# A change to a kernel

A Trainium2 kernel in raw Bass. Each change is traced through the code before it is run; then its result is given, and at the end why.

## The inputs

The reference program's inputs, by name, type and shape:

~~~text
L0_attn_x: float32 [8, 512, 128]
L0_attn_q_proj_weight: float32 [128, 128]
L0_attn_k_proj_weight: float32 [128, 128]
L0_attn_v_proj_weight: float32 [128, 128]
L0_attn_o_proj_weight: float32 [128, 128]
L0_ffn_router_w: float32 [64, 128]
L0_ffn_e_bias: float32 [64]
L0_ffn_Wg: float32 [64, 128, 64]
L0_ffn_Wu: float32 [64, 128, 64]
L0_ffn_Wd: float32 [64, 64, 128]
L0_ffn_SWg: float32 [128, 128]
L0_ffn_SWu: float32 [128, 128]
L0_ffn_SWd: float32 [128, 128]
~~~

## The kernel

This version passes the check below.

~~~python
import math
from contextlib import ExitStack
import concourse.bass as bass
from concourse import mybir
F32 = mybir.dt.float32
F32R = mybir.dt.float32r
BF16 = mybir.dt.bfloat16
ALU = mybir.AluOpType
ACT = mybir.ActivationFunctionType
AX_X = mybir.AxisListType.X
P = 128
B, S, D = 8, 512, 128
NH, C = 16, 8
NT = S // P
E, I = 64, 64
PAIRS = E * I // P
SHARED = 0
UNITS = PAIRS + 1
NG = 8
GE = E // NG
TK_STEPS = 20
CONSTS = 5
TOPG, TOPK = 4, 8
ROUTE_SCALE = 2.5
EPS = 1e-5
HG = 4
GROUPS = NH // HG
SPLIT_BY_DVE = 3
CHUNKS = 5
PARTS = 3
QK_ROWS = PARTS * PARTS * C
STACK = 96
VW = C + 1
VPAD = NH * VW + 32 - VW
BIG = 3.0e38
FOUND = 1.0e38
HEAD_COLS = 1280
KB_AT = (0, 512, 1024, 896)
ST_PARTS = ((0,), (1, 3), (2,))
MX_PARTS = ((0, 1), (2,), (3,))
def attention_places(max_at, st_at, pace, proj_at, stack_at, tail_at, tk_pace):
    out = [(proj_at - 3.4, "ld", 0), (proj_at, "q", 0), (proj_at + 1, "k", 0), (proj_at + 2, "v", 0),
           (tail_at - 4, "ldtok", 0)]
    for step in range(2):
        out += [(proj_at + 0.5 + 0.4 * step, "qsplit", step),
                (proj_at + 1.5 + 0.4 * step, "ksplit", step)]
    for g in range(GROUPS):
        last = HG * (g + 1) * pace
        out += [(stack_at[g] + 0.02, "rs", g),
                (max_at + last + 0.42 * pace, "mT", g),
                (st_at + last + 0.1 * pace, "pv", g), (st_at + last + 0.42 * pace, "ot", g),
                (st_at + last + 0.54 * pace, "on", g)]
        for step in range(4):
            out.append((max_at + last + (0.12 * step - 0.12) * pace, "mn", 4 * g + step))
    for h in range(NH):
        for part, off in enumerate((0.05, 0.33, 0.55)):
            out.append((max_at + (h + off) * pace, "mx", 3 * h + part))
        for part, off in enumerate((0.2, 0.45, 0.7)):
            out.append((st_at + (h + off) * pace, "st", 3 * h + part))
        out.append((st_at + (h + 0.72) * pace, "mask", h))
    for after_tail, kind, i in ((0.1, "attT", 0), (1.1, "oproj", 0), (1.4, "ln", 0), (1.6, "ln", 1),
                                (1.8, "ln", 2), (2.15, "x1", 0), (2.8, "x1T", 0), (3.7, "router", 0)):
        out.append((tail_at + after_tail, kind, i))
    for step in range(TK_STEPS):
        out.append((tail_at + 4.1 + tk_pace * step, "tk", step))
    out.append((tail_at + 4.3 + tk_pace * TK_STEPS, "coefT", 0))
    return out
STEADY = attention_places(-54, -43, 2, -60, (-57, -56.8, -51.9, -43.9), -10, 0.23)
PACKED = {0: attention_places(5, 12, 1, 0, (2.1, 2.2, 2.3, 2.4), 29, 0.15),
          1: attention_places(23, 31, 1, 14, (19, 23, 24.1, 28.1), 60, 0.15)}
BEYOND = 2.5
def moe_places():
    out = []
    for u in range(UNITS):
        out += [(u, "g", u), (u + 0.25, "u", u), (u + 0.3, "a", u), (u + 0.55, "b", u),
                (u + 2.2, "d", u)]
        if u != SHARED:
            out.append((u + 0.6, "h", u))
    for j in range(PAIRS // 2):
        out.append((2 * j - 1.35 if j else -0.7, "c", j))
    out += [(UNITS + 1.25, "fin", 0), (UNITS + 1.7, "finT", 0), (UNITS + 1.8, "ln", 3),
            (UNITS + 2.1, "ln", 4), (UNITS + 2.4, "ln", 5), (UNITS + 2.8, "finx", 0)]
    return out
def order(first_step, last_step, batches):
    out = []
    for n in batches:
        for at, kind, i in STEADY:
            if first_step <= math.floor(n + (at - BEYOND) / UNITS) <= last_step:
                out.append((n * UNITS + at, kind, n, i))
        if first_step <= n <= last_step:
            out += [(n * UNITS + at, kind, n, i) for at, kind, i in moe_places()]
    return [(kind, n, i) for _, kind, n, i in sorted(out, key=lambda x: x[0])]
def prologue_order():
    here = set(order(-2, -1, range(B)))
    out = [(at, kind, n, i) for n in PACKED for at, kind, i in PACKED[n] if (kind, n, i) in here]
    assert len(out) == len(here)
    out += [(at, "wld", 0, j) for j, at in enumerate((-3, -2.9, 2.0, 2.41, 2.42))]
    out += [(at, "chunk", 0, j) for j, at in enumerate((2.21, 2.22, 2.23, 4, 5))]
    return [(kind, n, i) for _, kind, n, i in sorted(out, key=lambda x: x[0])]
BANK_SM = ("q", "k", "v", "mx", "mT")
BANK_O = ("pv", "ot", "attT", "oproj", "x1T", "router", "coefT", "finT")
LN = ("oproj", "finT")
class Segment:
    def __init__(self, tasks):
        self.tasks = tasks
        self.numbers = {}
        for kinds in (BANK_SM, BANK_O, LN, ("q", "k")) + tuple((k,) for k in {t[0] for t in tasks}):
            here = [t for t in tasks if t[0] in kinds]
            self.numbers[kinds] = {t: n + 1 for n, t in enumerate(here)}
    def nth(self, kinds, task):
        return self.numbers.get(kinds, {}).get(task, 0)
    def total(self, kinds):
        return len(self.numbers.get(kinds, {}))
def build(nc, x, xT, wqT, wkT, wvT, woT, rwT, bias, Wg, Wu, Wd, SWgu, SWd, ident, causal, out):
    x_tok = x.rearrange("(b t p) d -> b p t d", t=NT, p=P)
    out_tok = out.rearrange("(b t p) d -> b p t d", t=NT, p=P)
    q_rows_dram = nc.dram_tensor("q_rows_dram", [PARTS, PARTS, C, NH, S], BF16).ap()
    k_rows_dram = nc.dram_tensor("k_rows_dram", [PARTS, PARTS, C, NH, S], BF16).ap()
    coef_dram = nc.dram_tensor("coef_dram", [2, E, S], F32).ap()
    PRO = Segment(prologue_order())
    BODY = Segment(order(0, 1, range(B)))
    EPI = Segment(order(6, 7, range(B)))
    BODY_RUNS = (B - 2) // 2
    with ExitStack() as ctx:
        def sb(name, shape, dt=F32):
            return ctx.enter_context(nc.sbuf_tensor(name, shape, dt))
        def bank(name):
            return ctx.enter_context(nc.psum_tensor(name, [P, 512], F32))
        sems = []
        def sem(name):
            s = ctx.enter_context(nc.semaphore(name))
            sems.append(s)
            return s
        wg_hi, wg_lo = sb("wg_hi", [P, E * I], F32R), sb("wg_lo", [P, E * I], F32R)
        wu_hi, wu_lo = sb("wu_hi", [P, E * I], F32R), sb("wu_lo", [P, E * I], F32R)
        wd_sb = sb("wd_sb", [P, PAIRS * D])
        sgu_hi, sgu_lo = sb("sgu_hi", [P, 2 * P], F32R), sb("sgu_lo", [P, 2 * P], F32R)
        sd_sb = sb("sd_sb", [P, D])
        wq_sb, wk_sb, wv_sb, wo_sb = (sb(f"w{n}_sb", [P, D]) for n in "qkvo")
        rw_sb = sb("rw_sb", [P, E])
        bias_sb = sb("bias_sb", [P, E])
        id_sb = sb("id_sb", [P, P])
        id_bf = sb("id_bf", [P, P], BF16)
        causal_sb = sb("causal_sb", [P, S], BF16)
        half_power = sb("half_power", [P, NT])
        xT_sb = sb("xT_sb", [P, S])
        xtok_sb = sb("xtok_sb", [P, NT, D])
        qk_parts = sb("qk_parts", [P, 2, PARTS, S], BF16)
        rest = sb("rest", [P, S])
        q_stack = sb("q_stack", [STACK, NH, S], BF16)
        k_stack = sb("k_stack", [STACK, NH, S], BF16)
        v_sb = sb("v_sb", [P, 2, NT, VPAD])
        max_out = sb("max_out", [P, 2, S], BF16)
        row_max = sb("row_max", [P, 2, HG, NT])
        max_rest = sb("max_rest", [P, HG * NT])
        max_parts = sb("max_parts", [P, PARTS, HG * NT], BF16)
        max_rows = sb("max_rows", [PARTS * HG * NT, P], BF16)
        probs = sb("probs", [P, HG, HEAD_COLS])
        ev = sb("ev", [P, S])
        rden = sb("rden", [P, NT, HG])
        att = sb("att", [P, NT, D])
        y = sb("y", [P, NT, D])
        stats = sb("stats", [P, NT, 6])
        mv = sb("mv", [P, NT, 2])
        var_eps = sb("var_eps", [P, NT])
        rstd = sb("rstd", [P, NT])
        x1 = sb("x1", [P, 2, NT, D])
        x1T = sb("x1T", [P, S])
        th = sb("th", [P, NT, E])
        sfc = sb("sfc", [P, NT * E])
        pair_hi = sb("pair_hi", [P, NT * NG * 4])
        pair_lo = sb("pair_lo", [P, NT * NG * 4])
        quad_a = sb("quad_a", [P, NT * NG * 2])
        quad_b = sb("quad_b", [P, NT * NG * 2])
        gs = sb("gs", [P, NT, NG + TOPG])
        g_top = sb("g_top", [P, NT, 8])
        g_keep = sb("g_keep", [P, NT, 8])
        g_found = sb("g_found", [P, NT, NG + TOPG])
        merge_tmp = sb("merge_tmp", [P, NT * NG * 2])
        g_mask = sb("g_mask", [P, NT, NG])
        e_top = sb("e_top", [P, NT, 8])
        chosen = sb("chosen", [P, NT, E])
        w_sum = sb("w_sum", [P, NT])
        coef_T = sb("coef_T", [E, 2, S])
        x1_hi, x1_lo = sb("x1_hi", [P, 2, S], F32R), sb("x1_lo", [P, 2, S], F32R)
        hid = sb("hid", [P, 3, S])
        coef_b = sb("coef_b", [P, 2, 2, S])
        ffn_T = sb("ffn_T", [P, S])
        out_sb = sb("out_sb", [P, NT, D])
        acc, pg, pu, ob = bank("acc"), bank("pg"), bank("pu"), bank("ob")
        sm_bank = bank("sm0"), bank("sm1")
        st_bank = bank("st0"), bank("st1")
        x_in = sem("x_in")
        xtok_in = sem("xtok_in")
        sm_full, sm_free = sem("sm_full"), sem("sm_free")
        ob_full, ob_free = sem("ob_full"), sem("ob_free")
        part1_done = sem("part1_done")
        parts_done = sem("parts_done")
        parts_stored = sem("parts_stored")
        stacked = [sem(f"stacked{g}") for g in range(GROUPS)]
        maxparts_done = sem("maxparts_done")
        maxrows_in = [sem(f"maxrows_in{g}") for g in range(GROUPS)]
        st_full, exp_done = sem("st_full"), sem("exp_done")
        probs_ready = sem("probs_ready")
        var_done, rstd_done, x1_done = sem("var_done"), sem("rstd_done"), sem("x1_done")
        x1hi_done, coef_done = sem("x1hi_done"), sem("coef_done")
        coef_stored = sem("coef_stored")
        c_in = [sem(f"c_in{j}") for j in range(2)]
        g_full, u_full, d_full = sem("g_full"), sem("u_full"), sem("d_full")
        tanh_done, a_done, b_done = sem("tanh_done"), sem("a_done"), sem("b_done")
        h_done = sem("h_done")
        acc_free = sem("acc_free")
        out_ready, out_stored = sem("out_ready"), sem("out_stored")
        dve_step = sem("dve_step")
        wqkv_in = sem("wqkv_in")
        w_in = sem("w_in")
        id_in = sem("id_in")
        split_in = [sem(f"split_in{j}") for j in range(CHUNKS)]
        hi_done = sem("hi_done")
        lo_done = sem("lo_done")
        waiting_free = sem("waiting_free")
        zero_done = sem("zero_done")
        const_done = sem("const_done")
        seg_done = ctx.enter_context(nc.semaphore("seg_done"))
        seg_go = ctx.enter_context(nc.semaphore("seg_go"))
        seg_ack = ctx.enter_context(nc.semaphore("seg_ack"))
        wide = E * I // 2
        waiting = probs[:, :, :].rearrange("p h c -> p (h c)")
        chunks = [(SWgu, sgu_hi[:, :], sgu_lo[:, :], hid[:, 0, 0:2 * P])]
        for cols, place in ((slice(0, wide), waiting), (slice(wide, 2 * wide), wd_sb)):
            chunks += [(Wg[:, cols], wg_hi[:, cols], wg_lo[:, cols], place[:, 0:wide]),
                       (Wu[:, cols], wu_hi[:, cols], wu_lo[:, cols], place[:, wide:2 * wide])]
        assert len(chunks) == CHUNKS
        small = [(wo_sb, woT), (rw_sb, rwT), (bias_sb, bias.unsqueeze(0).to_broadcast([P, E])), (sd_sb, SWd)]
        block = ctx.enter_context(nc.Block())
        def after(eng, seg, s, kinds, task, per=1):
            n = seg.nth(kinds, task)
            if n:
                eng.wait_ge(s, n * per)
        def bank_free(eng, seg, s, kinds, task, banks=1):
            n = seg.nth(kinds, task) - banks
            if n > 0:
                eng.wait_ge(s, n)
        def sm_of(seg, task):
            return sm_bank[seg.nth(BANK_SM, task) % 2]
        def group_nth(seg, kind, n, g):
            return sum(t[0] == kind and t[2] == g and t[1] <= n for t in seg.tasks)
        def end_segment(eng):
            eng.drain().then_inc(seg_done, 1)
            eng.wait_ge(seg_go, 1)
            eng.sem_inc(seg_ack, 1)
        def run(eng, tasks_of, last_too=False):
            tasks_of(PRO, 0)
            end_segment(eng)
            with eng.Fori(0, BODY_RUNS) as i:
                tasks_of(BODY, i * 2)
                end_segment(eng)
            tasks_of(EPI, 0)
        @block.sync
        def _(sp):
            for dst, src in ((wq_sb, wqT), (wk_sb, wkT), (wv_sb, wvT)):
                sp.dma_start(dst[:, :], src).then_inc(wqkv_in, 16)
            def tasks(seg, base):
                for kind, n, i in seg.tasks:
                    task = (kind, n, i)
                    par = n % 2
                    if kind == "wld":
                        sp.dma_start(chunks[i][3], chunks[i][0]).then_inc(split_in[i], 16)
                    if kind == "ld":
                        after(sp, seg, sm_full, BANK_SM, ("v", n - 1, 0))
                        sp.dma_start(xT_sb[:, :], xT[base + n]).then_inc(x_in, 16)
                    if kind == "ldtok":
                        after(sp, seg, ob_free, BANK_O, ("oproj", n - 1, 0))
                        sp.dma_start(xtok_sb[:, :, :], x_tok[base + n]).then_inc(xtok_in, 16)
                    if kind == "q" and seg is PRO and n == 0:
                        sp.dma_start(id_sb[:, :], ident).then_inc(id_in, 16)
                        sp.dma_start(hid[:, 2, :], causal).then_inc(id_in, 16)
                    if kind == "rs" and seg is PRO and (n, i) == (0, 0):
                        for dst, src in small:
                            sp.dma_start(dst[:, :], src).then_inc(w_in, 16)
                    if kind == "mT" and seg is PRO and (n, i) == (0, 1):
                        sp.wait_ge(lo_done, CHUNKS - SPLIT_BY_DVE)
                        sp.dma_start(wd_sb[:, :], Wd).then_inc(w_in, 16)
                    if kind in ("qsplit", "ksplit") and i == 1:
                        kind = kind[0]
                        after(sp, seg, parts_done, ("q", "k"), (kind, n, 0))
                        for g in range(GROUPS):
                            if seg.nth(("rs",), ("rs", n - 1, g)):
                                sp.wait_ge(stacked[g], 16 * 2 * group_nth(seg, "rs", n - 1, g))
                        for p in range(PARTS):
                            dst = q_rows_dram[p] if kind == "q" else k_rows_dram[:, p]
                            sp.dma_start(dst.rearrange("o c h t -> (c h) o t"),
                                         qk_parts[:, kind == "k", p, :].unsqueeze(1).to_broadcast([P, PARTS, S]))\
                                .then_inc(parts_stored, 16)
                    if kind == "rs" and seg is PRO and (n, i) == (0, 0):
                        sp.wait_ge(zero_done, 2)
                        sp.wait_ge(const_done, 1)
                    if kind == "rs":
                        after(sp, seg, parts_stored, ("q", "k"), ("k", n, 0), 16 * PARTS)
                        after(sp, seg, st_full, ("st",), ("st", n - 1, 3 * (HG * i + HG) - 1))
                        hs = slice(HG * i, HG * i + HG)
                        for stack, dram in ((q_stack, q_rows_dram), (k_stack, k_rows_dram)):
                            sp.dma_start(stack[0:QK_ROWS, hs, :], dram[:, :, :, hs].rearrange("a b c h t -> (a b c) h t"))\
                                .then_inc(stacked[i], 16)
                    if kind == "mT":
                        after(sp, seg, sm_free, BANK_SM, (kind, n, i))
                        dst = q_stack[QK_ROWS:QK_ROWS + PARTS, HG * i:HG * i + HG, :]
                        sp.dma_start(dst.rearrange("p h (t q) -> p (h t) q", q=P), max_rows[:, :])\
                            .then_inc(maxrows_in[i], 16)
                    if kind == "coefT":
                        after(sp, seg, ob_free, BANK_O, task)
                        sp.dma_start(coef_dram[par], coef_T[:, par, :]).then_inc(coef_stored, 16)
                    if kind == "c":
                        after(sp, seg, coef_stored, ("coefT",), ("coefT", n, 0), 16)
                        before = ("h", n, 2 * i - 2) if i >= 2 else ("h", n - 1, UNITS - 3 + 2 * i)
                        after(sp, seg, h_done, ("h",), before)
                        src = coef_dram[par, 4 * i:4 * i + 4].rearrange("(e j) t -> e (j t)", e=2)
                        sp.dma_start(coef_b[:, i % 2, :, :].rearrange("p j t -> p (j t)"),
                                     src.unsqueeze(0).to_broadcast([I, 2, 2 * S])).then_inc(c_in[i % 2], 16)
                    if kind == "finx":
                        after(sp, seg, out_ready, ("finx",), (kind, n, i))
                        sp.dma_start(out_tok[base + n], out_sb[:, :, :]).then_inc(out_stored, 16)
            def finish(seg, last=False):
                if seg is PRO:
                    sp.wait_ge(w_in, 16 * (len(small) + 1))
                for s, kinds, per in ((x_in, ("ld",), 16), (xtok_in, ("ldtok",), 16),
                                      (parts_stored, ("q", "k"), 16 * PARTS),
                                      (coef_stored, ("coefT",), 16), (out_stored, ("finx",), 16)):
                    if seg.total(kinds):
                        sp.wait_ge(s, seg.total(kinds) * per)
                for g in range(GROUPS):
                    for s, kind, per in ((stacked[g], "rs", 16 * 2), (maxrows_in[g], "mT", 16)):
                        many = sum(t[0] == kind and t[2] == g for t in seg.tasks)
                        if many:
                            sp.wait_ge(s, many * per)
                if last:
                    return
                sp.wait_ge(seg_done, 4)
                sp.sem_clear(range(sems[0].num, sems[-1].num + 1))
                sp.sem_clear(seg_done)
                sp.sem_inc(seg_go, 1)
                sp.wait_ge(seg_ack, 4)
                sp.sem_clear(seg_go)
                sp.sem_clear(seg_ack)
            tasks(PRO, 0)
            finish(PRO)
            with sp.Fori(0, BODY_RUNS) as i:
                tasks(BODY, i * 2)
                finish(BODY)
            tasks(EPI, 0)
            finish(EPI, last=True)
        @block.tensor
        def _(pe):
            def split_products(psum, hi, lo, par, first=True):
                pe.matmul(psum[:, :], hi, x1_hi[:, par, :], start=True, stop=False)
                pe.matmul(psum[:, :], hi, x1_lo[:, par, :], start=False, stop=False)
                return pe.matmul(psum[:, :], lo, x1_hi[:, par, :], start=False, stop=True)
            def tasks(seg, base):
                for kind, n, i in seg.tasks:
                    task = (kind, n, i)
                    par = n % 2
                    if kind in BANK_SM:
                        bank_free(pe, seg, sm_free, BANK_SM, task, banks=2)
                        sm = sm_of(seg, task)
                    if kind in BANK_O:
                        bank_free(pe, seg, ob_free, BANK_O, task)
                    if kind == "q" and seg is PRO and n == 0:
                        pe.wait_ge(wqkv_in, 16 * 3)
                    if kind == "mx" and seg is PRO and (n, i) == (0, 0):
                        pe.wait_ge(const_done, CONSTS)
                        pe.wait_ge(zero_done, 2)
                        pe.wait_ge(w_in, 16 * len(small))
                    if kind in ("q", "k"):
                        after(pe, seg, x_in, ("ld",), ("ld", n, 0), 16)
                        w = wq_sb if kind == "q" else wk_sb
                        pe.matmul(sm[:, :], w[:, :], xT_sb[:, :], start=True, stop=True).then_inc(sm_full, 1)
                    if kind == "v":
                        for t in range(NT):
                            mm = pe.matmul(sm[:, t * P:(t + 1) * P], xT_sb[:, t * P:(t + 1) * P], wv_sb[:, :],
                                           start=True, stop=True)
                        mm.then_inc(sm_full, 1)
                    if kind == "mx":
                        h, part = divmod(i, 3)
                        if i % (3 * HG) == 0 and seg.nth(("rs",), ("rs", n, h // HG)):
                            pe.wait_ge(stacked[h // HG], 16 * 2 * group_nth(seg, "rs", n, h // HG))
                        col = 0
                        for qb in MX_PARTS[part]:
                            wide = (qb + 1) * P
                            mm = pe.matmul(sm[:, col:col + wide], q_stack[0:QK_ROWS, h, qb * P:(qb + 1) * P],
                                           k_stack[0:QK_ROWS, h, 0:wide], start=True, stop=True)
                            col += wide
                        mm.then_inc(sm_full, 1)
                    if kind == "mT":
                        after(pe, seg, maxparts_done, ("mT",), task)
                        pe.transpose(sm[0:PARTS * HG * NT, 0:P // 2].bitcast(BF16),
                                     max_parts[:, :, :].rearrange("p a b -> p (a b)"), id_bf[:, :])\
                            .then_inc(sm_full, 1)
                    if kind == "st":
                        h, part = divmod(i, 3)
                        if i % (3 * HG) == 0 and seg.nth(("mT",), ("mT", n, h // HG)):
                            pe.wait_ge(maxrows_in[h // HG], 16 * group_nth(seg, "mT", n, h // HG))
                        bank_free(pe, seg, exp_done, ("st",), task, banks=2)
                        col = 0
                        for kb in ST_PARTS[part]:
                            wide = S - kb * P
                            mm = pe.matmul(st_bank[i % 2][:, col:col + wide], k_stack[:, h, kb * P:(kb + 1) * P],
                                           q_stack[:, h, kb * P:S], start=True, stop=True)
                            col += wide
                        mm.then_inc(st_full, 1)
                    if kind == "pv":
                        after(pe, seg, probs_ready, ("mask",), ("mask", n, HG * i + HG - 1))
                        after(pe, seg, sm_free, BANK_SM, ("v", n, 0))
                        for kb in range(NT):
                            wide = S - kb * P
                            for j in range(HG):
                                c0 = (HG * i + j) * VW
                                mm = pe.matmul(ob[32 * j:32 * j + 32, kb * P:S], v_sb[:, par, kb, c0:c0 + 32],
                                               probs[:, j, KB_AT[kb]:KB_AT[kb] + wide],
                                               start=(kb == 0), stop=(kb == NT - 1))
                        mm.then_inc(ob_full, 1)
                    if kind == "ot" or kind == "attT" or kind == "x1T" or kind == "finT":
                        if kind == "x1T":
                            after(pe, seg, x1_done, ("x1",), ("x1", n, 0))
                        if kind == "finT":
                            after(pe, seg, acc_free, ("fin",), ("fin", n, 0))
                        for t in range(NT):
                            src = {"ot": ev[:, t * P:(t + 1) * P], "attT": att[:, t, :],
                                   "x1T": x1[:, par, t, :], "finT": ffn_T[:, t * P:(t + 1) * P]}[kind]
                            mm = pe.transpose(ob[:, t * P:(t + 1) * P], src, id_sb[:, :])
                        mm.then_inc(ob_full, 1)
                    if kind == "oproj" or kind == "router":
                        lhs, rhs, wide = (ev, wo_sb, D) if kind == "oproj" else (x1T, rw_sb, E)
                        for t in range(NT):
                            mm = pe.matmul(ob[:, t * wide:(t + 1) * wide], lhs[:, t * P:(t + 1) * P], rhs[:, :],
                                           start=True, stop=True)
                        mm.then_inc(ob_full, 1)
                    if kind == "coefT":
                        after(pe, seg, coef_done, ("coefT",), task)
                        for t in range(NT):
                            mm = pe.transpose(ob[0:E, t * P:(t + 1) * P], chosen[:, t, :], id_sb[:, :])
                        mm.then_inc(ob_full, 1)
                    if kind == "g":
                        bank_free(pe, seg, a_done, ("g",), task)
                        after(pe, seg, ob_free, BANK_O, ("x1T", n, 0))
                        w = slice((i - 1) * P, i * P)
                        hi, lo = (sgu_hi[:, 0:P], sgu_lo[:, 0:P]) if i == SHARED else (wg_hi[:, w], wg_lo[:, w])
                        split_products(pg, hi, lo, par).then_inc(g_full, 1)
                    if kind == "u":
                        bank_free(pe, seg, b_done, ("u",), task)
                        w = slice((i - 1) * P, i * P)
                        hi, lo = (sgu_hi[:, P:2 * P], sgu_lo[:, P:2 * P]) if i == SHARED else (wu_hi[:, w], wu_lo[:, w])
                        split_products(pu, hi, lo, par).then_inc(u_full, 1)
                    if kind == "d":
                        if i == SHARED:
                            after(pe, seg, b_done, ("b",), ("b", n, i))
                            after(pe, seg, acc_free, ("fin",), ("fin", n - 1, 0))
                        else:
                            after(pe, seg, h_done, ("h",), ("h", n, i))
                        w = sd_sb[:, :] if i == SHARED else wd_sb[:, (i - 1) * D:i * D]
                        pe.matmul(acc[:, :], w, hid[:, i % 3, :], start=(i == 0), stop=(i == UNITS - 1))\
                            .then_inc(d_full, 1)
            run(pe, tasks)
        @block.scalar
        def _(act):
            def tasks(seg, base):
                for kind, n, i in seg.tasks:
                    task = (kind, n, i)
                    par = n % 2
                    if kind == "chunk":
                        _, hi, _, place = chunks[i]
                        act.wait_ge(split_in[i], 16)
                        act.activation(hi, place, ACT.Copy).then_inc(hi_done, 1)
                    if kind in ("q", "k"):
                        after(act, seg, sm_full, BANK_SM, task)
                        after(act, seg, parts_stored, ("q", "k"), ("k", n - 1, 0), 16 * PARTS)
                        act.activation(qk_parts[:, kind == "k", 0, :], sm_of(seg, task)[:, :], ACT.Copy).then_inc(part1_done, 1)
                    if kind == "st":
                        h, part = divmod(i, 3)
                        after(act, seg, st_full, ("st",), task)
                        if seg is PRO and (n, i) == (0, 0):
                            act.wait_ge(waiting_free, SPLIT_BY_DVE)
                        if part == 0 and h % HG == 0:
                            before = ("pv", n, h // HG - 1) if h else ("pv", n - 1, GROUPS - 1)
                            after(act, seg, ob_full, BANK_O, before)
                        wide = sum(S - kb * P for kb in ST_PARTS[part])
                        at = KB_AT[ST_PARTS[part][0]]
                        act.activation(probs[:, h % HG, at:at + wide], st_bank[i % 2][:, 0:wide], ACT.Exp,
                                       scale=C ** -0.5).then_inc(exp_done, 1)
                    if kind in ("pv", "attT"):
                        after(act, seg, ob_full, BANK_O, task)
                        act.activation(ev[:, :], ob[:, :], ACT.Copy).then_inc(ob_free, 1)
                    if kind == "x1T":
                        after(act, seg, ob_full, BANK_O, task)
                        act.activation(x1T[:, :], ob[:, :], ACT.Copy)
                        after(act, seg, u_full, ("u",), ("u", n - 2, UNITS - 1))
                        act.activation(x1_hi[:, par, :], ob[:, :], ACT.Copy).then_inc(x1hi_done, 1)
                    if kind == "router":
                        after(act, seg, ob_full, BANK_O, task)
                        act.activation(th[:, :, :].rearrange("p t e -> p (t e)"), ob[:, 0:NT * E], ACT.Tanh,
                                       scale=0.5).then_inc(ob_free, 1)
                    if kind == "coefT":
                        after(act, seg, ob_full, BANK_O, task)
                        after(act, seg, coef_stored, ("coefT",), ("coefT", n - 2, 0), 16)
                        act.activation(coef_T[:, par, :], ob[0:E, :], ACT.Copy).then_inc(ob_free, 1)
                    if kind == "g":
                        after(act, seg, g_full, ("g",), task)
                        before = ("d", n, i - 3) if i >= 3 else ("d", n - 1, UNITS + i - 3)
                        after(act, seg, d_full, ("d",), before)
                        act.activation(hid[:, i % 3, :], pg[:, :], ACT.Tanh, scale=0.5).then_inc(tanh_done, 1)
                    if kind == "fin":
                        after(act, seg, d_full, ("d",), ("d", n, UNITS - 1))
                        after(act, seg, ob_full, BANK_O, ("finT", n - 1, 0))
                        act.activation(ffn_T[:, :], acc[:, :], ACT.Copy).then_inc(acc_free, 1)
            run(act, tasks)
        @block.gpsimd
        def _(pool):
            pool.memset(k_stack[64:STACK, :, :], 1.0).then_inc(zero_done, 1)
            pool.wait_ge(zero_done, 1)
            pool.memset(v_sb[:, :, :, :], 0.0).then_inc(zero_done, 1)
            def tasks(seg, base):
                for kind, n, i in seg.tasks:
                    task = (kind, n, i)
                    if kind == "chunk" and i >= SPLIT_BY_DVE:
                        _, hi, lo, place = chunks[i]
                        pool.wait_ge(hi_done, i + 1)
                        pool.tensor_tensor(lo, place, hi.bitcast(F32), ALU.subtract).then_inc(lo_done, 1)
                    if kind == "mask":
                        after(pool, seg, exp_done, ("st",), ("st", n, 3 * i + 2))
                        blocks = probs[:, i % HG, :].rearrange("p (a b) -> p a b", b=P)
                        for diagonal in (blocks[:, 0:5:4, :], blocks[:, 7:9, :]):
                            ins = pool.affine_select(out=diagonal, in_=diagonal, compare_op=ALU.is_ge, fill=0.0,
                                                     base=0, pattern=[[0, 2], [1, P]], channel_multiplier=-1)
                        ins.then_inc(probs_ready, 1)
                    if kind == "ln" and i % 3 == 2:
                        after(pool, seg, var_done, LN, ("oproj" if i == 2 else "finT", n, 0))
                        pool.tensor_tensor(rstd[:, :], var_eps[:, :], half_power[:, :], ALU.pow)\
                            .then_inc(rstd_done, 1)
                    if kind == "h":
                        after(pool, seg, b_done, ("b",), ("b", n, i))
                        half, j = divmod(i - 1, 2)
                        many = sum(t[0] == "c" and (t[1], t[2]) <= (n, half) and t[2] % 2 == half % 2
                                   for t in seg.tasks)
                        if many and seg.nth(("c",), ("c", n, half)):
                            pool.wait_ge(c_in[half % 2], 16 * many)
                        pool.tensor_tensor(hid[:, i % 3, :], hid[:, i % 3, :], coef_b[:, half % 2, j, :], ALU.mult)\
                            .then_inc(h_done, 1)
            run(pool, tasks)
        @block.vector
        def _(dve):
            steps = [0]
            last_of = {}
            def done(ins, chain):
                steps[0] += 1
                ins.then_inc(dve_step, 1)
                last_of[chain] = steps[0]
            def ready(chain):
                if chain in last_of:
                    dve.wait_ge(dve_step, last_of[chain])
            dve.memset(q_stack[64:STACK, :, :], 0.0).then_inc(const_done, 1)
            dve.memset(half_power[:, :], -0.5).then_inc(const_done, 1)
            dve.memset(gs[:, :, NG:NG + TOPG], -BIG)
            dve.memset(g_keep[:, :, TOPG:8], -BIG)
            dve.wait_ge(id_in, 32)
            dve.tensor_copy(id_bf[:, :], id_sb[:, :]).then_inc(const_done, 1)
            dve.tensor_copy(causal_sb[:, :], hid[:, 2, :]).then_inc(const_done, 1)
            def add_residual(seg, task, x_in):
                after(dve, seg, ob_full, BANK_O, task)
                dve.tensor_tensor(y[:, :, :].rearrange("p t d -> p (t d)"), ob[:, :],
                                  x_in.rearrange("p t d -> p (t d)"), ALU.add).then_inc(ob_free, 1)
            def norm_step(seg, i, task):
                if i == 0:
                    after(dve, seg, ob_free, BANK_O, task)
                    for t in range(NT):
                        last = dve.bn_stats(stats[:, t, :], y[:, t, :])
                    done(last, "ln")
                elif i == 1:
                    ready("ln")
                    for t in range(NT):
                        last = dve.bn_aggr(mv[:, t, :], stats[:, t, :])
                    done(last, "ln")
                else:
                    ready("ln")
                    dve.tensor_scalar(var_eps[:, :], mv[:, :, 1], EPS, None, ALU.add).then_inc(var_done, 1)
            def normalise(seg, task, dst, s):
                after(dve, seg, rstd_done, LN, task)
                for t in range(NT):
                    last = dve.tensor_scalar(dst[:, t, :], y[:, t, :], mv[:, t, 0:1], rstd[:, t:t + 1],
                                             ALU.subtract, ALU.mult)
                last.then_inc(s, 1)
            sfc_groups = sfc[:, :].rearrange("p (g e) -> p g e", e=GE)
            def pairs_of(ap, many):
                both = ap[:, 0:many].rearrange("p (g e) -> p g e", e=2)
                return both[:, :, 0], both[:, :, 1]
            def merge(many, hi, lo, hi_out, lo_out):
                m = many // 2
                dve.tensor_tensor(merge_tmp[:, 0:m], *pairs_of(lo, many), ALU.max)
                dve.tensor_tensor(hi_out[:, 0:m], *pairs_of(hi, many), ALU.max)
                return dve.tensor_tensor(lo_out[:, 0:m], *pairs_of(hi, many), ALU.min)
            def merge_rest(many, lo_out):
                m = many // 2
                return dve.tensor_tensor(lo_out[:, 0:m], lo_out[:, 0:m], merge_tmp[:, 0:m], ALU.max)
            def each_tile(f):
                for t in range(NT):
                    last = f(t)
                return last
            def routing_step(i):
                last = None
                if i == 0:
                    last = dve.tensor_scalar(th[:, :, :], th[:, :, :], 0.5, 0.5, ALU.mult, ALU.add)
                elif i == 1:
                    last = dve.tensor_tensor(sfc[:, :].rearrange("p (t e) -> p t e", t=NT), th[:, :, :],
                                             bias_sb[:, :].unsqueeze(1).to_broadcast([P, NT, E]), ALU.add)
                elif i == 2:
                    dve.tensor_tensor(pair_hi[:, :], *pairs_of(sfc, NT * E), ALU.max)
                    last = dve.tensor_tensor(pair_lo[:, :], *pairs_of(sfc, NT * E), ALU.min)
                elif i == 3:
                    last = merge(NT * E // 2, pair_hi, pair_lo, quad_a, quad_b)
                elif i == 4:
                    last = merge_rest(NT * E // 2, quad_b)
                elif i == 5:
                    last = merge(NT * E // 4, quad_a, quad_b, pair_hi, pair_lo)
                elif i == 6:
                    last = merge_rest(NT * E // 4, pair_lo)
                elif i == 7:
                    last = dve.tensor_tensor(gs[:, :, 0:NG], pair_hi[:, 0:NT * NG].rearrange("p (t g) -> p t g", t=NT),
                                             pair_lo[:, 0:NT * NG].rearrange("p (t g) -> p t g", t=NT), ALU.add)
                elif i == 8:
                    last = each_tile(lambda t: dve.max(g_top[:, t, :], gs[:, t, 0:NG]))
                elif i == 9:
                    last = dve.tensor_copy(g_keep[:, :, 0:TOPG], g_top[:, :, 0:TOPG])
                elif i == 10:
                    last = each_tile(lambda t: dve.match_replace(g_found[:, t, :], g_keep[:, t, :], gs[:, t, :], BIG))
                elif i == 11:
                    last = dve.tensor_scalar(g_mask[:, :, :], g_found[:, :, 0:NG], FOUND, None, ALU.is_ge)
                elif i == 12:
                    last = dve.tensor_tensor(sfc_groups, sfc_groups, g_mask[:, :, :].rearrange("p t g -> p (t g)")
                                             .unsqueeze(2).to_broadcast([P, NT * NG, GE]), ALU.mult)
                elif i == 13:
                    last = each_tile(lambda t: dve.max(e_top[:, t, :], sfc[:, t * E:(t + 1) * E]))
                elif i == 14:
                    last = each_tile(lambda t: dve.match_replace(chosen[:, t, :], e_top[:, t, :],
                                                                 sfc[:, t * E:(t + 1) * E], BIG))
                elif i == 15:
                    last = dve.scalar_tensor_tensor(chosen[:, :, :], chosen[:, :, :], FOUND, th[:, :, :],
                                                    ALU.is_ge, ALU.mult)
                elif i == 16:
                    last = dve.reduce_sum(w_sum[:, :], chosen[:, :, :], AX_X)
                elif i == 17:
                    last = dve.tensor_scalar(w_sum[:, :], w_sum[:, :], 1e-20, None, ALU.add)
                elif i == 18:
                    last = dve.reciprocal(w_sum[:, :], w_sum[:, :])
                else:
                    dve.scalar_tensor_tensor(chosen[:, :, :], chosen[:, :, :], 0.5 * ROUTE_SCALE,
                                             w_sum[:, :].unsqueeze(2).to_broadcast([P, NT, E]),
                                             ALU.mult, ALU.mult).then_inc(coef_done, 1)
                    return
                done(last, "tk")
            def tasks(seg, base):
                steps[0] = 0
                last_of.clear()
                for kind, n, i in seg.tasks:
                    task = (kind, n, i)
                    par = n % 2
                    if kind == "chunk" and i < SPLIT_BY_DVE:
                        _, hi, lo, place = chunks[i]
                        dve.wait_ge(hi_done, i + 1)
                        dve.tensor_tensor(lo, place, hi.bitcast(F32), ALU.subtract).then_inc(waiting_free, 1)
                    if kind in ("q", "k"):
                        after(dve, seg, part1_done, ("q", "k"), task)
                        bank_free(dve, seg, parts_done, ("q", "k"), task)
                        dve.tensor_tensor(rest[:, :], sm_of(seg, task)[:, :], qk_parts[:, kind == "k", 0, :],
                                          ALU.subtract).then_inc(sm_free, 1)
                    if kind in ("qsplit", "ksplit"):
                        parts = qk_parts[:, kind == "ksplit"]
                        if i == 0:
                            after(dve, seg, sm_free, BANK_SM, (kind[0], n, 0))
                            done(dve.tensor_copy(parts[:, 1, :], rest[:, :]), kind)
                        else:
                            ready(kind)
                            dve.tensor_tensor(parts[:, 2, :], rest[:, :], parts[:, 1, :], ALU.subtract)\
                                .then_inc(parts_done, 1)
                    if kind == "v" and seg is PRO and n == 0:
                        dve.wait_ge(zero_done, 2)
                        for half in range(2):
                            ones = v_sb[:, half, :, 0:NH * VW].rearrange("p t (h e) -> p t h e", e=VW)[:, :, :, C]
                            last = dve.memset(ones, 1.0)
                        last.then_inc(const_done, 1)
                    if kind == "v":
                        after(dve, seg, sm_full, BANK_SM, task)
                        after(dve, seg, ob_full, BANK_O, ("pv", n - 2, GROUPS - 1))
                        dst = v_sb[:, par, :, 0:NH * VW].rearrange("p t (h e) -> p t h e", e=VW)[:, :, :, 0:C]
                        dve.tensor_copy(dst, sm_of(seg, task)[:, :].rearrange("p (t h c) -> p t h c", t=NT, c=C))\
                            .then_inc(sm_free, 1)
                    if kind == "mx":
                        h, part = divmod(i, 3)
                        after(dve, seg, sm_full, BANK_SM, task)
                        col = 0
                        for qb in MX_PARTS[part]:
                            wide = (qb + 1) * P
                            last = dve.tensor_tensor_reduce(
                                out=max_out[:, seg.nth(BANK_SM, task) % 2, col:col + wide],
                                in0=sm_of(seg, task)[:, col:col + wide], in1=causal_sb[:, S - wide:S],
                                scale=1.0, scalar=-BIG, op0=ALU.add, op1=ALU.max,
                                accum_out=row_max[:, h // HG % 2, h % HG, qb:qb + 1])
                            col += wide
                        last.then_inc(sm_free, 1)
                    if kind == "mn":
                        g, step = divmod(i, 4)
                        rm = row_max[:, g % 2, :, :].rearrange("p h t -> p (h t)")
                        if step == 0:
                            after(dve, seg, sm_free, BANK_SM, ("mx", n, 3 * (HG * g + HG) - 1))
                            done(dve.tensor_scalar(max_parts[:, 0, :], rm, -1.0, None, ALU.mult), "mn")
                        elif step == 1:
                            ready("mn")
                            done(dve.scalar_tensor_tensor(max_rest[:, :], rm, -1.0, max_parts[:, 0, :],
                                                          ALU.mult, ALU.subtract), "mn")
                        elif step == 2:
                            ready("mn")
                            done(dve.tensor_copy(max_parts[:, 1, :], max_rest[:, :]), "mn")
                        else:
                            ready("mn")
                            dve.tensor_tensor(max_parts[:, 2, :], max_rest[:, :], max_parts[:, 1, :],
                                              ALU.subtract).then_inc(maxparts_done, 1)
                    if kind == "mT":
                        after(dve, seg, sm_full, BANK_SM, task)
                        before = ("mT", n, i - 1) if i else ("mT", n - 1, GROUPS - 1)
                        if seg.nth(("mT",), before):
                            dve.wait_ge(maxrows_in[before[2]], 16 * group_nth(seg, *before))
                        dve.tensor_copy(max_rows[:, :], sm_of(seg, task)[0:PARTS * HG * NT, 0:P // 2].bitcast(BF16))\
                            .then_inc(sm_free, 1)
                    if kind == "ot":
                        after(dve, seg, ob_full, BANK_O, task)
                        o = ob[:, :].rearrange("p (t j e) -> p t j e", j=HG, e=32)
                        done(dve.reciprocal(rden[:, :, :], o[:, :, :, C]), "on")
                    if kind == "on":
                        ready("on")
                        o = ob[:, :].rearrange("p (t j e) -> p t j e", j=HG, e=32)
                        dst = att[:, :, i * HG * C:(i + 1) * HG * C].rearrange("p t (j c) -> p t j c", c=C)
                        dve.tensor_tensor(dst, o[:, :, :, 0:C], rden[:, :, :].unsqueeze(3)
                                          .to_broadcast([P, NT, HG, C]), ALU.mult).then_inc(ob_free, 1)
                    if kind == "oproj":
                        after(dve, seg, xtok_in, ("ldtok",), ("ldtok", n, 0), 16)
                        add_residual(seg, task, xtok_sb[:, :, :])
                    if kind == "ln":
                        norm_step(seg, i % 3, ("oproj" if i < 3 else "finT", n, 0))
                    if kind == "x1":
                        normalise(seg, ("oproj", n, 0), x1[:, par], x1_done)
                    if kind == "x1T":
                        after(dve, seg, x1hi_done, ("x1T",), task)
                        dve.tensor_tensor(x1_lo[:, par, :], ob[:, :], x1_hi[:, par, :].bitcast(F32),
                                          ALU.subtract).then_inc(ob_free, 1)
                    if kind == "tk":
                        if i == 0:
                            after(dve, seg, ob_free, BANK_O, ("router", n, 0))
                        else:
                            ready("tk")
                        routing_step(i)
                    if kind == "a":
                        after(dve, seg, tanh_done, ("g",), ("g", n, i))
                        dve.scalar_tensor_tensor(hid[:, i % 3, :], hid[:, i % 3, :], 1.0, pg[:, :],
                                                 ALU.add, ALU.mult).then_inc(a_done, 1)
                    if kind == "b":
                        after(dve, seg, a_done, ("a",), ("a", n, i))
                        after(dve, seg, u_full, ("u",), ("u", n, i))
                        if i == SHARED:
                            ins = dve.scalar_tensor_tensor(hid[:, i % 3, :], hid[:, i % 3, :], 0.5, pu[:, :],
                                                           ALU.mult, ALU.mult)
                        else:
                            ins = dve.tensor_tensor(hid[:, i % 3, :], hid[:, i % 3, :], pu[:, :], ALU.mult)
                        ins.then_inc(b_done, 1)
                    if kind == "finT":
                        add_residual(seg, task, x1[:, par])
                    if kind == "finx":
                        after(dve, seg, out_stored, ("finx",), ("finx", n - 1, 0), 16)
                        normalise(seg, ("finT", n, 0), out_sb, out_ready)
            run(dve, tasks)
def kernel(**inputs):
    import numpy as np
    import concourse.bacc as bacc
    from concourse.bass_utils import run_bass_kernel_spmd
    a = {k.removeprefix("L0_attn_").removeprefix("L0_ffn_"): np.asarray(v) for k, v in inputs.items()}
    quads = {k: a[k].reshape(E // 4, 2, 2, *a[k].shape[1:]) for k in ("Wg", "Wu", "Wd")}
    arrays = {
        "x": a["x"].reshape(B * S, D),
        "xT": a["x"].transpose(0, 2, 1),
        **{f"w{n}T": a[f"{n}_proj_weight"].reshape(NH, C, D).transpose(1, 0, 2).reshape(D, D).T for n in "qk"},
         "wvT": a["v_proj_weight"].T,
        "woT": a["o_proj_weight"].T, "rwT": a["router_w"].T, "bias": a["e_bias"],
        "Wg": quads["Wg"].transpose(3, 0, 2, 4, 1).reshape(D, E * I),
        "Wu": quads["Wu"].transpose(3, 0, 2, 4, 1).reshape(D, E * I),
        "Wd": quads["Wd"].transpose(3, 1, 0, 2, 4).reshape(P, PAIRS * D),
        "SWgu": np.concatenate([a["SWg"], a["SWu"]], axis=1), "SWd": a["SWd"],
        "ident": np.eye(P, dtype=np.float32),
        "causal": np.where(np.arange(S)[None, :] > np.arange(P)[:, None] + S - P, -BIG, 0.0).astype(np.float32),
    }
    arrays = {k: np.ascontiguousarray(v) for k, v in arrays.items()}
    nc = bacc.Bacc("TRN2", target_bir_lowering=False, num_devices=1)
    aps = {k: nc.dram_tensor(f"in_{k}", v.shape, mybir.dt.from_np(v.dtype), kind="ExternalInput").ap()
           for k, v in arrays.items()}
    out = nc.dram_tensor("out_0", (B * S, D), F32, kind="ExternalOutput").ap()
    build(nc, out=out, **aps)
    r = run_bass_kernel_spmd(nc, [{f"in_{k}": v for k, v in arrays.items()}], core_ids=[0])
    return r.results[0]["out_0"].reshape(B, S, D)
~~~

## The check

Each version is built for the chip and then run in the instruction-level simulator with its race detector on. The run must end, and the outputs must be finite and agree with the reference within bounds. A version can fail by a data race, a semaphore race, a deadlock, NaN or inf, wrong values, a read of memory that it has not written, or a refusal by the build. The simulator fills memory that was never written with NaN and refuses most reads of bytes that still belong to an earlier tile.

## Change 1, to the kernel above

~~~diff
--- before.py
+++ after.py
@@ -64,11 +64,12 @@
     for step in range(TK_STEPS):
         out.append((tail_at + 4.1 + tk_pace * step, "tk", step))
     out.append((tail_at + 4.3 + tk_pace * TK_STEPS, "coefT", 0))
+    out += [(max(-0.7, out[-1][0] + 0.1), "c", 0), (max(0.3, out[-1][0] + 0.2), "c", 1)]
     return out
 STEADY = attention_places(-54, -43, 2, -60, (-57, -56.8, -51.9, -43.9), -10, 0.23)
 PACKED = {0: attention_places(5, 12, 1, 0, (2.1, 2.2, 2.3, 2.4), 29, 0.15),
           1: attention_places(23, 31, 1, 14, (19, 23, 24.1, 28.1), 60, 0.15)}
-BEYOND = 2.5
+BEYOND = 4.5
 def moe_places():
     out = []
     for u in range(UNITS):
@@ -76,8 +77,8 @@
                 (u + 2.2, "d", u)]
         if u != SHARED:
             out.append((u + 0.6, "h", u))
-    for j in range(PAIRS // 2):
-        out.append((2 * j - 1.35 if j else -0.7, "c", j))
+    for j in range(2, PAIRS // 2):
+        out.append((2 * j - 1.35, "c", j))
     out += [(UNITS + 1.25, "fin", 0), (UNITS + 1.7, "finT", 0), (UNITS + 1.8, "ln", 3),
             (UNITS + 2.1, "ln", 4), (UNITS + 2.4, "ln", 5), (UNITS + 2.8, "finx", 0)]
     return out
@@ -85,7 +86,7 @@
     out = []
     for n in batches:
         for at, kind, i in STEADY:
-            if first_step <= math.floor(n + (at - BEYOND) / UNITS) <= last_step:
+            if first_step <= math.floor(n + max((at - BEYOND) / UNITS, -2)) <= last_step:
                 out.append((n * UNITS + at, kind, n, i))
         if first_step <= n <= last_step:
             out += [(n * UNITS + at, kind, n, i) for at, kind, i in moe_places()]
@@ -211,6 +212,7 @@
         h_done = sem("h_done")
         acc_free = sem("acc_free")
         out_ready, out_stored = sem("out_ready"), sem("out_stored")
+        last_stored = ctx.enter_context(nc.semaphore("last_stored"))
         dve_step = sem("dve_step")
         wqkv_in = sem("wqkv_in")
         w_in = sem("w_in")
@@ -319,13 +321,16 @@
                                      src.unsqueeze(0).to_broadcast([I, 2, 2 * S])).then_inc(c_in[i % 2], 16)
                     if kind == "finx":
                         after(sp, seg, out_ready, ("finx",), (kind, n, i))
-                        sp.dma_start(out_tok[base + n], out_sb[:, :, :]).then_inc(out_stored, 16)
+                        if seg.nth(("finx",), task) == 1:
+                            sp.sem_clear(last_stored)
+                        sp.dma_start(out_tok[base + n], out_sb[:, :, :])\
+                            .then_inc(last_stored if seg.nth(("finx",), task) == 2 else out_stored, 16)
             def finish(seg, last=False):
                 if seg is PRO:
                     sp.wait_ge(w_in, 16 * (len(small) + 1))
                 for s, kinds, per in ((x_in, ("ld",), 16), (xtok_in, ("ldtok",), 16),
                                       (parts_stored, ("q", "k"), 16 * PARTS),
-                                      (coef_stored, ("coefT",), 16), (out_stored, ("finx",), 16)):
+                                      (coef_stored, ("coefT",), 16)):
                     if seg.total(kinds):
                         sp.wait_ge(s, seg.total(kinds) * per)
                 for g in range(GROUPS):
@@ -333,7 +338,16 @@
                         many = sum(t[0] == kind and t[2] == g for t in seg.tasks)
                         if many:
                             sp.wait_ge(s, many * per)
+                for half in range(2):
+                    many = sum(t[0] == "c" and t[2] % 2 == half for t in seg.tasks)
+                    if many:
+                        sp.wait_ge(c_in[half], 16 * many)
+                if seg.total(("finx",)):
+                    sp.wait_ge(out_stored, 16)
+                else:
+                    sp.sem_inc(last_stored, 16)
                 if last:
+                    sp.wait_ge(last_stored, 16)
                     return
                 sp.wait_ge(seg_done, 4)
                 sp.sem_clear(range(sems[0].num, sems[-1].num + 1))
@@ -771,7 +785,7 @@
                     if kind == "finT":
                         add_residual(seg, task, x1[:, par])
                     if kind == "finx":
-                        after(dve, seg, out_stored, ("finx",), ("finx", n - 1, 0), 16)
+                        dve.wait_ge(last_stored if seg.nth(("finx",), task) == 1 else out_stored, 16)
                         normalise(seg, ("finT", n, 0), out_sb, out_ready)
             run(dve, tasks)
 def kernel(**inputs):
~~~

### Trace

1. The diff, hunk by hunk.
- `attention_places` gains `("c", 0)` and `("c", 1)`, which load `coef_b` and increment `c_in[0]` and `c_in[1]`.
- `BEYOND` goes from 2.5 to 4.5, which moves the segment cut.
- `moe_places` now emits `c` only for j = 2..15.
- `order` clamps the offset at -2.
- A semaphore `last_stored` is created between `out_stored` and `dve_step`, not through `sem()`.
- SP `finx` clears `last_stored` at the first `finx` of a segment, and the second store increments it in place of `out_stored`.
- SP `finish` drops the full `out_stored` total. It adds `c_in` waits, one `out_stored` wait or a `sem_inc(last_stored, 16)`, and a final wait when `last`.
- DVE `finx` waits on `last_stored` or `out_stored`.

2. Position of the moved `c` tasks. In STEADY, `coefT` is at -10 + 4.3 + 0.23*20 = -1.1. The list literal is evaluated before `+=`, so both `out[-1]` mean `coefT`, giving c0 = -0.7 and c1 = 0.3. For c1, (0.3 - 4.5)/33 is about -0.13, so its floor places it in segment step n-1. In PACKED[0], `coefT` is at 29 + 4.3 + 3 = 36.3, so the pair sits at 36.4 and 36.5, behind the store. Batch 0's pair is therefore in PRO, batch 1's and 2's in BODY, and batch 7's in EPI. Each lies one step before its use or in the same segment.

3. Is `coef_b` complete before `h` reads it? For batch 0 in BODY, `seg.nth(("c",), ("c", n, half))` is 0 for half 0 and 1, so `h` does not wait. The new lines `sp.wait_ge(c_in[half], 16 * many)` in PRO's `finish` cover that, before `seg_go`. For half 2, `many` is 1 and the wait is 16, matching the first even `c` of BODY. For c(2,0), `before` is h(1,30), placed at 63.6 against 65.3. For c(2,1) it is h(1,32), at 65.6 against 66.3. The slots are drained before reuse, so this closes.

4. The clamp and the new cut. The earliest task is `ld` at -63.4. (-63.4 - 4.5)/33 is -2.06, which the clamp lifts to -2, so the task stays in step n-2 and `assert len(out) == len(here)` sees the same set. The cut inside a batch is now at -28.5. Does it split a bank handover?
- `on` for g = 0 is at -33.92 and `pv` for g = 1 is at -26.8, so no `ot`/`on` pair is divided.
- `mx` for h = 12 ends at -28.9 and `mT` for g = 2 is at -29.16, all before the cut.
- `st` for h = 7 is divided: part 0 at -28.6, parts 1 and 2 at -28.1 and -27.6. Part 0's exp lands in `probs` before the drain. The next segment starts at i = 22 on bank 0, and banks alternate from there. `mask` for h = 7 waits on i = 23, in its own segment.
No count is shifted.

5. Now the store semaphores. In PRO there is no `finx`: the MoE steps begin at n = 0, outside steps -2..-1. `finish(PRO)` therefore takes the `else` branch, `sp.sem_inc(last_stored, 16)`, and the value becomes 16. `last` is False, so SP goes on to `sp.wait_ge(seg_done, 4)` and then `sp.sem_clear(range(sems[0].num, sems[-1].num + 1))`.

6. Does that clear cover `last_stored`? It is not appended to `sems`, but the clear is by number range, not by membership. The range runs from `x_in` (first) to `const_done` (last). `last_stored` is entered after `out_stored` and before `dve_step`, `wqkv_in`, ..., `const_done`. `seg_done`, `seg_go` and `seg_ack` are created after `const_done`, outside the range, and get clears of their own. For the range to cover the cleared set in the passing code at all, numbers must rise in creation order. The number of `last_stored` then falls strictly inside the range. Its value goes from 16 back to 0.

7. BODY, first trip. Batches n = 0 and n = 1 have `finx` numbers 1 and 2. DVE reaches `finx` of n = 0: `seg.nth(("finx",), task) == 1`, so it executes `dve.wait_ge(last_stored, 16)` with the value 0. Who could raise it? The increments of `last_stored` are the `sem_inc` in `finish` when a segment has no `finx` (only PRO, already past), and the second store of BODY.

8. The second store is SP's `finx` for n = 1. SP runs in order and first meets `finx` for n = 0, where `after(sp, seg, out_ready, ("finx",), ...)` waits for `out_ready` 1. That increment comes from `normalise(seg, ("finT", n, 0), out_sb, out_ready)`, which DVE issues only after the blocked wait. SP therefore waits on DVE and DVE waits on a later SP instruction. The other engines stall behind these two, and `seg_done` never reaches 4. The cycle does not depend on timing.

9. Could a race be met earlier? In PRO, the increment and the range clear of `last_stored` are both on SP, and no DMA has touched the semaphore. DVE's wait lies beyond `seg_go`. The clear in SP's `finx` follows `out_ready` and is never reached. A later hazard, the range clear against a second store still in flight, is never reached either. The new waits take legal counts: DMA increments remain 16.

10. Weighing. The moved coefficient loads and the new cut hold up on every line traced. The certain fault is that the range clear wipes the credit of 16 set in PRO, so the first `finx` of BODY blocks for ever. It is met on every schedule, before any possible race of the late store against a clear. The forecast is a hang.

Verdict before the run: it deadlocks (chance of passing: 4 in 100).

### Result

The version deadlocked.

~~~text
DeadlockException: Deadlock detected!
simulate(): machine quiescent with 5 timeline(s) still parked — deadlock:
  Core 0: DVE waits for SP, SP waits for DVE.
  The program has branches, so an instruction said to be still to come may never run.
  Core 0: DVE is stuck at I-5798 (EventSemaphore, just before kernel.py:601): last_stored (Sem139) is 0 and must be >= 16. SP I-363 (DMACopy, kernel.py:326) would add 16, but comes 61 instructions after I-267, where SP is stuck; 1 more instruction would add to it.
  Core 0: SP is stuck at I-267 (ISA, kernel.py:325): out_ready (Sem137) is 0 and must be >= 1. DVE I-5802 (TensorScalarPtr, kernel.py:601) would add 1, but comes 4 instructions after I-5798, where DVE is stuck; 3 more instructions would add to it.
  Core 0: PE is stuck at I-1800 (EventSemaphore, just before kernel.py:409): sm_free (Sem103) is 51 and must be >= 52. DVE I-6893 (ISA, kernel.py:714) adds 1 on each pass of its loop, and DVE is stuck in that loop at I-5798; 119 more instructions would add to it.
  Core 0: ACT is stuck at I-3824 (EventSemaphore, just before kernel.py:523): g_full (Sem129) is 37 and must be >= 38. PE I-1064 (Matmult, kernel.py:371) adds 1 on each pass of its loop, and PE is stuck in that loop at I-1800; 131 more instructions would add to it.
  Core 0: PL is stuck at I-4552 (EventSemaphore, just before kernel.py:559): b_done (Sem134) is 36 and must be >= 37. DVE I-5358 (TensorScalarPtr, kernel.py:780) adds 1 on each pass of its loop, and DVE is stuck in that loop at I-5798; 131 more instructions would add to it.
~~~

## Trying a fix

Steps 6 to 8 of the trace found this fault: `last_stored`, Sem139, reads 0 against 16 at I-5798 because the range clear wiped the PRO credit, leaving SP at I-267 on `out_ready`. The repair must place its number outside the cleared range, beside `seg_done`, `seg_go` and `seg_ack`.

~~~diff
--- before.py
+++ after.py
@@ -213,5 +213,4 @@
         acc_free = sem("acc_free")
         out_ready, out_stored = sem("out_ready"), sem("out_stored")
-        last_stored = ctx.enter_context(nc.semaphore("last_stored"))
         dve_step = sem("dve_step")
         wqkv_in = sem("wqkv_in")
@@ -227,4 +226,5 @@
         seg_go = ctx.enter_context(nc.semaphore("seg_go"))
         seg_ack = ctx.enter_context(nc.semaphore("seg_ack"))
+        last_stored = ctx.enter_context(nc.semaphore("last_stored"))
         wide = E * I // 2
         waiting = probs[:, :, :].rearrange("p h c -> p (h c)")
~~~

The credit of 16 now outlives each range clear, and so does a store in flight at a segment's end. SP's own clear follows `out_ready`, hence DVE's wait for the full 16, so it is ordered after every increment it erases. No count changes. The remaining risk is a later fault in the moved `c` loads or the new cut, hidden until now; the counts recounted there close, so a pass is likely. Chance of passing: 88 in 100.

The patched version passed the check.

The patched version passes, which confirms the cure: the credit now survives the range clear, and no wait or order is added. It keeps the whole change, the overlap of the second store with the next segment included, and no other printed place needs the same mend. The moved `c` loads and the new cut passed only together with it, so neither is proven alone; the patched version was not run on a chip.

## Why change 1 failed

The deciding rule comes from the code: `sp.sem_clear(range(sems[0].num, sems[-1].num + 1))` clears by number, so leaving a semaphore out of `sems` does not protect one created between `x_in` and `const_done`. Before the change, no count had to outlive that clear: `finish` waited for the full `out_stored` total first. A chip would hang too; the Trainium skill's "Debugging Trainium Hangs" page names an unsatisfiable set of semaphore waits as a cause.

The trace in hindsight. The verdict was right. Step 6 decided it, by reading the clear as a number range and not as membership of `sems`; steps 7 and 8 close the cycle that the message prints.

Step 3's "For half 2, `many` is 1 and the wait is 16" speaks of batch 0 and is true there, but the step leaves batch 1 unchecked. `many` counts every even `c` up to (n, half) in BODY's tasks. For n = 1, half 2, these are c(0,2) to c(0,14), seven, plus c(1,0) and c(1,2): nine, so the wait is 144. The count also holds there.

Step 7's list of the increments of `last_stored` is incomplete: EPI's second store also adds 16, as the message's "1 more instruction" shows. It comes after the blocked BODY and cannot help.

The runs bear out step 6's inference that numbers rise in creation order. Step 9's later hazard, the range clear against a second store still in flight, is gone in the patched version, because the same move takes `last_stored` out of that clear. SP's own clear at the first `finx` follows DVE's wait for the full 16, through `out_ready`, so it erases only increments that were already counted.

To carry over. When a semaphore must carry a value across a bulk clear given as a range of numbers, check where it is created relative to the first and last of that range, since leaving it off the list does not keep it out. Then follow its initial credit through the clear to the first wait.
